# A change to a kernel

A Trainium2 kernel in raw Bass. Each change is traced through the code before it is run; then its result is given, and at the end why.

## The inputs

From the reference program:

~~~python
kernel_name = 'mk_adj_preln_d1_adj_r2_de90ef'
_drawn_inputs = setup_inputs
def setup_inputs(seed: int=0):
    np.random.seed(seed)
    _w = jnp.asarray
    def _rec_inputs():
        import jax
        import jax.numpy as jnp
        _gk = jax.random.key(seed)
        x = -0.0005207 + 1.001 * jax.random.normal(jax.random.fold_in(_gk, 1), (4096, 256), jnp.float32)
        _w = (1.0 + jnp.arange(4096, dtype=jnp.float32)) ** (-0.5)
        _w = _w / _w.mean()
        _pij = jnp.clip(0.000488281 * _w[:, None] * _w[None, :], 0.0, 1.0)
        _a = jax.random.uniform(jax.random.fold_in(_gk, 2), (4096, 4096)) < _pij
        _a = jnp.logical_or(_a, jnp.eye(4096, dtype=bool))
        _af = _a.astype(jnp.float32)
        _af = _af * jax.random.uniform(jax.random.fold_in(_gk, 3), (4096, 4096), jnp.float32, 0.05, 1)
        adj = _af
        return (x, adj)
    x, adj = _rec_inputs()
    def _L0_gnn_setup():
        import jax, jax.numpy as jnp
        import numpy as np
        N, D_IN, D_ATTN, STEPS, P_NUC, TAU = (2048, 256, 64, 2, 0.9, 1.0)
        LN_EPS = 1e-05
        def _xavier(key, shape):
            fan_in, fan_out = (shape[-2], shape[-1])
            lim = np.sqrt(6.0 / (fan_in + fan_out))
            return jax.random.uniform(key, shape, jnp.float32, -lim, lim)
        def _adj_from_feats(Xa, W1, W2, W3):
            Q = Xa @ W1
            K = Xa @ W3
            logits = Q @ W2 @ K.T / TAU
            idx = jnp.argsort(-logits, axis=1)
            vals = jnp.take_along_axis(logits, idx, axis=1)
            csum = jnp.cumsum(jax.nn.softmax(vals, axis=1), axis=1)
            k_i = jnp.sum(csum < P_NUC, axis=1) + 1
            ranks = jnp.arange(logits.shape[1])[None, :]
            keep_sorted = ranks < k_i[:, None]
            inv = jnp.argsort(idx, axis=1)
            keep = jnp.take_along_axis(keep_sorted, inv, axis=1)
            masked = jnp.where(keep, logits, -jnp.inf)
            return jax.nn.softmax(masked, axis=1)
        key = jax.random.key(seed)
        ks = jax.random.split(key, 9)
        return {'X': jax.random.normal(ks[0], (N, D_IN), jnp.float32), 'S': jax.random.uniform(ks[1], (N, N), jnp.float32), 'W1': _xavier(ks[2], (D_IN, D_ATTN)), 'W2': _xavier(ks[3], (D_ATTN, D_ATTN)), 'W3': _xavier(ks[4], (D_IN, D_ATTN)), 'U1': _xavier(ks[5], (STEPS, D_IN, D_IN)), 'U2': _xavier(ks[6], (STEPS, D_IN, D_IN)), 'U3': _xavier(ks[7], (STEPS, D_IN, D_IN)), 'gamma': jnp.ones((D_IN,), jnp.float32), 'beta': jnp.zeros((D_IN,), jnp.float32)}
    _L0_gnn_all = _L0_gnn_setup()
    _L0_gnn_in = {k: v for k, v in _L0_gnn_all.items() if k in ('W1', 'W2', 'W3', 'U1', 'U2', 'U3', 'gamma', 'beta')}
    del _L0_gnn_all
    return {'x': x, 'adj': adj, 'L0_gnn_W1': _L0_gnn_in['W1'], 'L0_gnn_W2': _L0_gnn_in['W2'], 'L0_gnn_W3': _L0_gnn_in['W3'], 'L0_gnn_U1': _L0_gnn_in['U1'], 'L0_gnn_U2': _L0_gnn_in['U2'], 'L0_gnn_U3': _L0_gnn_in['U3'], 'L0_gnn_gamma': _L0_gnn_in['gamma'], 'L0_gnn_beta': _L0_gnn_in['beta']}
def setup_inputs(seed=0):
    import zlib
    import numpy as np
    out = dict(_drawn_inputs(seed))
    spreads = {'L0_gnn_gamma': (1.0, 0.2), 'L0_gnn_beta': (0.0, 0.1)}
    factors = {}
    for name, (base, spread) in spreads.items():
        noise = np.random.default_rng([zlib.crc32(name.encode()), seed]).standard_normal(out[name].shape)
        drawn = base * np.exp(spread * noise) if base else spread * noise
        out[name] = jnp.asarray(drawn.astype(out[name].dtype))
    for name, factor in factors.items():
        out[name] = (out[name] * factor).astype(out[name].dtype)
    return out
~~~

## The kernel

This version passes the check below. Parts that the changes do not touch are left out, as marked.

~~~python
import math
import numpy as np
import concourse.bass as bass
from concourse import mybir
from contextlib import ExitStack
F32 = mybir.dt.float32
F32R = mybir.dt.float32r
BF16 = mybir.dt.bfloat16
U16 = mybir.dt.uint16
U32 = mybir.dt.uint32
ALU = mybir.AluOpType
ACT = mybir.ActivationFunctionType
AX_X = mybir.AxisListType.X
P = 128
N = 4096
D = 256
DC = D // P
DA = 64
T = N // P
LW = 1024
LCH = N // LW
BANK = 512
TB = 4
NTB = T // TB
UB = 6 * DC // TB
ROOM = 0.05
PIECE = 4
NPIECE = T // PIECE
RING = 4
GROUP = 4
NGROUP = T // GROUP
P_NUC = 0.9
EPS = 1e-5
PARTS = 4
BUFS = 3
BODY = (T - 5) // BUFS
POINTS = (2, 3)
AIMS = ((12.0, 14.0), (16.0, 16.0, 16.0, 18.0))
ROUNDS_OF_8 = (4, 6)
NSEG = 16
SEG = N // NSEG
PAD = 8
NEAR = 0.6
QUANTILE = 2.5632
DENSITY = 0.1755
FLOOR = 2.5e-4
AIM = 3.0
FADE = 0.7
EDGE = 0.02
ROUND_PASSES = 4
ROUNDS = 44
TOP = 1.0001
FAR = 1e5
SLACK = 4e-6
class Chain:
    def __init__(self, eng, sem):
        self.eng, self.sem, self.base, self.k = eng, sem, 0, 0
    def __call__(self, ins):
        self.mark(ins)
        self.wait()
    def mark(self, ins):
        ins.then_inc(self.sem, 1)
        self.k += 1
    def wait(self):
        self.eng.wait_ge(self.sem, self.base + self.k)
def build(nc, x, adj_t, W1, W2, W3, U1, U2, U3, gamma, beta, out):
    ctx = ExitStack()
    with ctx:
        def sb(name, shape, dt=F32):
            return ctx.enter_context(nc.sbuf_tensor(name, shape, dt))
        def ps(name, shape):
            return ctx.enter_context(nc.psum_tensor(name, shape, F32))
        def sem(name):
            return ctx.enter_context(nc.semaphore(name))
        h_dram = nc.dram_tensor("h_dram", [P, T, D], F32).ap()
        xa_dram = nc.dram_tensor("xa_dram", [T, P, D], F32).ap()
        q_dram = nc.dram_tensor("q_dram", [2, T, P, 2, P], F32).ap()
        nodes = sb("nodes", [P, T, D + 1])
        big = sb("big", [P, T, 2 * D])
        k_stack = sb("k_stack", [P, N], F32R)
        q_tile = sb("q_tile", [P, BUFS, 2, P], F32R)
        probs = sb("probs", [P, BUFS, N])
        dump = sb("dump", [P, N], mybir.dt.int8)
        adj_ring = sb("adj_ring", [P, RING, PIECE, P])
        scratch = sb("scratch", [P, NSEG * (SEG + PAD)])
        window = scratch[:, :].rearrange("p (k n) -> p k n", k=NSEG)
        tied = scratch[:, 0:N // 2].bitcast(BF16)
        rank = scratch[:, N // 2:N].bitcast(U16)
        xt = sb("xt", [P, 2, BANK])
        stage = sb("stage", [P, 6 * D])
        shared = sb("shared", [P, 4 * P])
        w3d = shared[:, 0:2 * P].rearrange("p (c n) -> p c n", c=DC)
        w1 = shared[:, 2 * P:3 * P].rearrange("p (c n) -> p c n", c=DC)
        w2d = shared[0:DA, 3 * P:4 * P]
        t1 = stage[0:DA, 4 * D:6 * D]
        q_parts = probs[:, 0:2, :]
        groups = [scratch[:, k * GROUP * D:(k + 1) * GROUP * D] for k in range(2)]
        u_all = sb("u_all", [P, 6, DC, D])
        ident = sb("ident", [P, P])
        gam = sb("gam", [P, D])
        bet = sb("bet", [P, D])
        xa_out = sb("xa_out", [P, 2, D])
        h_in = y_t = xa_out[:, 0, :]
        x_in = xa_out[:, 1, :]
        bn = sb("bn", [P, 6])
        ln_a = sb("ln_a", [P, T])
        rinv = sb("rinv", [P, T])
        cinv = sb("cinv", [P, T])
        ln_b, ln_c = rinv, cinv
        x_stats = stage[:, 0:6 * T].rearrange("p (t k) -> p t k", k=6)
        x_mean = stage[:, 6 * T:7 * T]
        small = sb("small", [P, 39])
        dbg = sb("dbg", [P, 10])
        part_min = sb("part_min", [P, BUFS, LCH])
        negmax = small[:, 4:7]
        rkept = small[:, 10:13]
        target = small[:, 13:14]
        thr = small[:, 14:15]
        negthr = small[:, 15:16]
        above = small[:, 16:17]
        limit = small[:, 17:18]
        kept = small[:, 18:19]
        numer = small[:, 19:20]
        ratio = small[:, 20:21]
        gap = small[:, 21:23]
        below = small[:, 23:24]
        upper = small[:, 24:25]
        way, least, most, slack = (small[:, k:k + 1] for k in (25, 32, 33, 34))
        cut, spare, floor, tie_count = (small[:, k:k + 1] for k in (35, 36, 37, 38))
        fin = small[:, 26:32]
        lo = sb("lo", [P, 2])
        hi = sb("hi", [P, 2])
        new = sb("new", [P, 3])
        reaches = sb("reaches", [P, 2], U32)
        misses = sb("misses", [P, 2], U32)
        sums = sb("sums", [P, BUFS, 2])
        points = sb("points", [P, BUFS, 3])
        minus = sb("minus", [P, 3])
        relus = sb("relus", [P, BUFS, 3])
        signs = sb("signs", [P, BUFS, 3])
        guess = sb("guess", [P, 16])
        fixed = sb("fixed", [P, 7])
        ends = sb("ends", [P, 4, 4])
        at_points = sb("at_points", [P, 3, 3])
        cand = shared[:, 0:8 * NSEG]
        cand_left = shared[:, P:P + 8 * NSEG]
        best = shared[:, 2 * P:2 * P + 8 * max(ROUNDS_OF_8)]
        best_sum = shared[:, 2 * P + 48:2 * P + 48 + 8 * max(ROUNDS_OF_8)]
        best_ok = cand_left
        cand_tied = shared[:, 3 * P:3 * P + 4 * NSEG].bitcast(BF16)
        cand_rank = shared[:, 3 * P + 64:3 * P + 64 + 4 * NSEG].bitcast(BF16)
        flag = sb("flag", [P, 32])
        flag_t = sb("flag_t", [P, 32])
        pad = sb("pad", [P, 2])
        flag_q = sb("flag_q", [P, 4])
        flag_i = sb("flag_i", [P, 1], mybir.dt.int32)
        logits = ps("logits", [P, 2, LW])
        tr = ps("tr", [P, 2, BANK])
        acc = ps("acc", [P, 2, D])
        sx = ps("sx", [P, BANK])
        x_loaded = [sem(f"x_loaded{k}") for k in range(PARTS)]
        w_loaded = sem("w_loaded")
        consts = sem("consts")
        var_ready = sem("var_ready")
        std_ready = sem("std_ready")
        affine_ready = sem("affine_ready")
        h_ready = sem("h_ready")
        h_stored = sem("h_stored")
        staged = sem("staged")
        p_tr_full = sem("p_tr_full")
        p_xt_ready = sem("p_xt_ready")
        t1_full = sem("t1_full")
        k_full = sem("k_full")
        t1_ready = sem("t1_ready")
        q_full = sem("q_full")
        kq_hi = sem("kq_hi")
        kq_done = sem("kq_done")
        q_stored = sem("q_stored")
        q_loaded = [sem(f"q_loaded{b}") for b in range(BUFS)]
        logits_full = sem("logits_full")
        logits_free = sem("logits_free")
        negmax_ready = sem("negmax_ready")
        exp_done = sem("exp_done")
# ... lines 184 to 212 left out
        def loads(u, s):
            return len(range(u % BUFS, T, BUFS)) * s
        def searched(t, s):
            return t + T * s
        def batches(t, s):
            return t * (NTB + UB) + T * NTB if s else t * NTB
        def batch_free(k):
            return k - 1 if k >= 2 else 0
        def at(t):
            return bass.ds(t, 1)
        @block.sync
        def _(sp):
# ... lines 225 to 227 left out
            def load_projections():
                sp.dma_start(w1[:, :, :], W1.rearrange("(c p) n -> p c n", p=P)).then_inc(w_loaded, 16)
                for half in range(2):
                    cols = slice(half * DA, (half + 1) * DA)
                    sp.dma_start(w3d[:, :, cols], W3.rearrange("(c p) n -> p c n", p=P)).then_inc(w_loaded, 16)
                    sp.dma_start(w2d[:, cols], W2).then_inc(w_loaded, 16)
            load_projections()
            for s in range(2):
                for j, U in enumerate((U1, U2, U3)):
                    sp.dma_start(u_all[:, 3 * s + j, :, :],
                                 U[s, :, :].rearrange("(c p) n -> p c n", p=P)).then_inc(w_loaded, 16)
# ... lines 239 to 249 left out
                def load_q(u, b):
                    sp.dma_start(q_tile[:, b, :, :].bitcast(F32), q_dram[s, at(u), :, :, :]).then_inc(q_loaded[b], 16)
                def load_adj(t, pieces):
                    for k in pieces:
                        n = t * NPIECE + (T * s * NPIECE + k)
                        if not isinstance(t, int) or n >= RING:
                            sp.wait_ge(adj_used, n + (1 - RING))
                            if s == 0:
                                sp.wait_ge(cols_added, n + (1 - RING))
                        sp.dma_start(adj_ring[:, k % RING, :, :],
                                     adj_t[at(t), :, k * PIECE:(k + 1) * PIECE, :]).then_inc(adj_loaded[k % RING], 16)
                def finish_rows(t):
                    if not isinstance(t, int) or t > 0:
                        sp.wait_ge(o_ready, t)
                        sp.dma_start(out[bass.ds(t * P - P, P), :], x_in).then_inc(o_stored, 16)
                        sp.wait_ge(o_stored, t * 16)
                    sp.dma_start(h_in.rearrange("p (a d) -> p a d", a=1), h_dram[:, at(t), :]).then_inc(hx_loaded, 16)
                    sp.dma_start(x_in, x[bass.ds(t * P, P), :]).then_inc(hx_loaded, 16)
                def tile(t, b, last=False):
                    if not last:
                        sp.wait_ge(logits_full, t * LCH + (T * s * LCH + LCH))
                        load_q(t + 3, b)
                    load_adj(t, range(RING))
                    if s == 1 and not (isinstance(t, int) and t == 0):
                        finish_rows(t - 1)
                    load_adj(t, range(RING, NPIECE))
# ... lines 276 to 310 left out
                def copy_group(g, b):
                    if s == 0:
                        pool.wait_ge(h_ready, g * GROUP + GROUP)
                    if not isinstance(g, int) or g >= 2:
                        pool.wait_ge(p_tr_full, g * 2 + (2 * NGROUP * s - 2))
                    pool.tensor_copy(groups[b].rearrange("p (j d) -> p j d", d=D),
                                     nodes[:, bass.ds(g * GROUP, GROUP), 0:D]).then_inc(staged, 1)
# ... lines 318 to 322 left out
                def add_columns(t, pieces):
                    for k in pieces:
                        pool.wait_ge(adj_loaded[k % RING], t * (16 * NPIECE // RING) + 16 * (k // RING + 1))
                        cols = big[:, k * PIECE:(k + 1) * PIECE, D:D + P]
                        pool.tensor_tensor(out=cols, in0=cols, in1=adj_ring[:, k % RING, :, :],
                                           op=ALU.add).then_inc(cols_added, 1)
                        pool.wait_ge(cols_added, t * NPIECE + (k + 1))
                if s == 0:
                    def tile(t):
                        add_columns(t, range(NPIECE))
                else:
                    pool.wait_ge(big_ready, T)
                    def tile(t):
                        if not isinstance(t, int) or t > 0:
                            pool.wait_ge(xt_used, batches(t, s))
                        pool.tensor_copy(stage[:, 0:2 * D].rearrange("p (a d) -> p a d", a=1), big[:, at(t), :]).then_inc(copied, 1)
                        pool.tensor_copy(stage[:, 2 * D:3 * D].rearrange("p (a d) -> p a d", a=1), nodes[:, at(t), 0:D]).then_inc(copied, 1)
# ... lines 340 to 343 left out
        def _(act):
# ... lines 345 to 351 left out
            for s in range(2):
                def transposed(g):
                    for c in range(DC):
                        act.wait_ge(p_tr_full, g * 2 + (2 * NGROUP * s + c + 1))
                        act.activation(xt[:, c, :], tr[:, c, :], ACT.Copy).then_inc(p_xt_ready, 1)
                def project(g, last=False):
                    act.wait_ge(t1_full, g + (NGROUP * s + 1))
                    act.activation(t1, logits[0:DA, 0, BANK:2 * BANK], ACT.Copy).then_inc(t1_ready, 1)
                    act.wait_ge(k_full, g + (NGROUP * s + 1))
                    act.activation(k_stack[:, bass.ds(g * BANK, BANK)], logits[:, 0, 0:BANK], ACT.Copy).then_inc(kq_hi, 1)
                    if not last:
                        transposed(g + 1)
                    act.wait_ge(q_full, g + (NGROUP * s + 1))
                    act.activation(q_parts[:, 0, bass.ds(g * BANK, BANK)].bitcast(F32R), logits[:, 1, 0:BANK],
                                   ACT.Copy).then_inc(kq_hi, 1)
# ... lines 367 to 370 left out
                def search_pass(t, b, k):
# ... lines 372 to 384 left out
                    elif k == 1:
# ... lines 386 to 396 left out
                        q.mark(act.activation(point0, spread, ACT.Identity, scale=2.0, bias=lead))
                        q(act.activation(points[:, b, 0:1], spread, ACT.Exp, scale=2.0, bias=lead))
                        q.mark(act.activation(minus[:, 0:1], points[:, b, 0:1], ACT.Copy, scale=-1.0))
                        q.mark(act.activation(next1, root, ACT.Identity, scale=-2 * P_NUC / DENSITY, bias=point0))
                        q(act.activation(next2, root, ACT.Identity, scale=-4 * P_NUC / DENSITY, bias=point0))
                    elif k % 2 == 0:
                        act.wait_ge(passes_done, done)
                        act.activation(dump[:, :], probs[:, b, :], ACT.Relu, bias=minus[:, e:e + 1],
                                       accum_out=relus[:, b, e:e + 1]).then_inc(passes_done, 1)
                    else:
                        act.wait_ge(passes_done, done)
                        act.activation(dump[:, :], probs[:, b, :], ACT.Sign, bias=minus[:, e:e + 1],
                                       accum_out=signs[:, b, e:e + 1]).then_inc(passes_done, 1)
                        if e < 2:
                            log_next = (next1, next2)[e]
                            act.wait_ge(passes_done, done + 1)
                            q(act.activation(left, signs[:, b, e:e + 1], ACT.Identity, scale=0.5, bias=fixed[:, 2 + e + 3 * s:3 + e + 3 * s]))
                            q(act.activation(gain, left, ACT.Identity, scale=points[:, b, e:e + 1], bias=relus[:, b, e:e + 1]))
                            if e == 0:
                                q.mark(act.activation(next2, gain, ACT.Identity, scale=rate, bias=next2))
                            q(act.activation(left, gain, ACT.Identity, scale=rate, bias=log_next))
                            q(act.activation(left, left, ACT.Relu, scale=-1.0, bias=fixed[:, 4:5]))
                            q(act.activation(points[:, b, e + 1:e + 2], left, ACT.Exp, scale=-1.0, bias=fixed[:, 4:5]))
                            q.mark(act.activation(minus[:, e + 1:e + 2], points[:, b, e + 1:e + 2], ACT.Copy, scale=-1.0))
                        if e == POINTS[s] - 1:
                            if e < 2:
# ... lines 423 to 428 left out
                def to_sbuf(t, k):
                    act.wait_ge(tr_full, batches(t, s) + (k + 1))
                    act.wait_ge(xt_used, batches(t, s) + batch_free(k))
                    act.activation(xt[:, k % 2, :], tr[:, k % 2, :], ACT.Copy).then_inc(xt_ready, 1)
                def inverse_std(t):
                    act.wait_ge(var2_ready, t + 1)
                    act.activation(fin[:, 1:2], fin[:, 0:1], ACT.Ln).then_inc(log_done, 1)
                    act.wait_ge(log_done, t + 1)
                    act.activation(fin[:, 2:3], fin[:, 1:2], ACT.Exp, scale=-0.5).then_inc(rstd_ready, 1)
# ... lines 438 to 481 left out
                def transpose_group(g, b):
                    pe.wait_ge(staged, g + (NGROUP * s + 1))
                    if not isinstance(g, int) or g > 0:
                        pe.wait_ge(p_xt_ready, g * 2 + NGROUP * s * 2)
                    for c in range(DC):
                        for j in range(GROUP):
                            ins = nc.tensor.transpose(tr[:, c, j * P:(j + 1) * P],
                                                      groups[b][:, j * D + c * P:j * D + (c + 1) * P], ident[:, :])
                        ins.then_inc(p_tr_full, 1)
# ... lines 491 to 514 left out
                def logit_rows(t, b, nth, parts=range(LCH)):
                    pe.wait_ge(q_loaded[b], nth * 16 + loads(b, s) * 16)
                    for k in parts:
                        n = t * LCH + (T * s * LCH + k)
                        if not isinstance(t, int) or n >= 2:
                            pe.wait_ge(logits_free, n - 1)
                        for j in range(LW // BANK):
                            cols = slice(k * LW + j * BANK, k * LW + (j + 1) * BANK)
                            o = logits[:, k % 2, j * BANK:(j + 1) * BANK]
                            nc.tensor.matmul(o, q_tile[:, b, 0, :], k_stack[:, cols], start=True, stop=False)
                            ins = nc.tensor.matmul(o, q_tile[:, b, 1, :], k_stack[:, cols], start=False, stop=True)
                        ins.then_inc(logits_full, 1)
                def adj_piece(t, k):
                    if k == 0:
                        pe.wait_ge(sx_read, t + T * s)
                    width = D + 1 if s == 0 else 2 * D
                    src = nodes if s == 0 else big
                    pe.wait_ge(adj_loaded[k % RING],
                               t * (16 * NPIECE // RING) + (T * s * NPIECE // RING + k // RING + 1) * 16)
                    for c in range(PIECE):
                        ch = k * PIECE + c
                        ins = nc.tensor.matmul(sx[:, 0:width], adj_ring[:, k % RING, c, :], src[:, ch, 0:width],
                                               start=ch == 0, stop=ch == T - 1)
                    ins.then_inc(adj_used, 1)
                def batch(t, k, block_of):
                    pe.wait_ge(xt_ready, batches(t, s) + batch_free(k))
                    for j in range(TB):
                        ins = nc.tensor.transpose(tr[:, k % 2, j * P:(j + 1) * P], block_of(k, j), ident[:, :])
                    ins.then_inc(tr_full, 1)
                def attend(t, b, logits_of=None):
                    def block_of(k, j):
                        return probs[:, b, (k * TB + j) * P:(k * TB + j + 1) * P]
                    pe.wait_ge(masked, t + (T * s + 1))
                    batch(t, 0, block_of)
                    if not isinstance(t, int) or t + s > 0:
                        pe.wait_ge(xa_ready, t + T * s)
                    if s and not (isinstance(t, int) and t == 0):
                        pe.wait_ge(y_read, t)
                    for k in range(NTB):
                        if k + 1 < NTB:
                            batch(t, k + 1, block_of)
                        adj_piece(t, k)
                        pe.wait_ge(xt_ready, batches(t, s) + (k + 1))
                        for j in range(TB):
                            ch = k * TB + j
                            ins = nc.tensor.matmul(acc[:, 0, :], xt[:, k % 2, j * P:(j + 1) * P], nodes[:, ch, 0:D],
                                                   start=ch == 0, stop=ch == T - 1)
                        ins.then_inc(xt_used, 1)
                        if logits_of is not None and k in (NTB // 2, NTB - 2):
                            half = (k - NTB // 2) // (NTB // 2 - 2) * 2
                            logit_rows(t + 3, b, logits_of, range(half, half + 2))
                def u_products(t):
                    def block_of(k, j):
                        n = (k - NTB) * TB + j
                        return stage[:, n * P:(n + 1) * P]
                    pe.wait_ge(copied, t * 2 + 2)
                    pe.wait_ge(sx_read, t + (T + 1))
                    pe.wait_ge(xa_ready, t + (T + 1))
                    batch(t, NTB, block_of)
                    for k in range(NTB, NTB + UB):
                        if k + 1 < NTB + UB:
                            batch(t, k + 1, block_of)
                        pe.wait_ge(xt_ready, batches(t, s) + (k + 1))
                        for j in range(TB):
                            n = (k - NTB) * TB + j
                            ins = nc.tensor.matmul(acc[:, 1, :], xt[:, k % 2, j * P:(j + 1) * P],
                                                   u_all[:, n // DC, n % DC, :], start=n == 0, stop=n == UB * TB - 1)
                        ins.then_inc(xt_used, 1)
                def tile(t, b, nth):
                    left = T - t if isinstance(t, int) else T
                    attend(t, b, nth + 1 if left > 3 else None)
                    if s:
                        u_products(t)
                logit_rows(0, 0, 1)
                logit_rows(1, 1, 1)
                logit_rows(2, 2, 1)
                tile(0, 0, 1)
                tile(1, 1, 1)
                with pe.Fori(0, BODY) as i:
                    for k in range(2, BUFS + 2):
                        tile(i * BUFS + k, k % BUFS, i + (k // BUFS + 1))
                for t in range(T - 3, T):
                    tile(t, t % BUFS, t // BUFS + 1)
        @block.vector
        def _(dve):
            v = nc.vector
            seq = Chain(dve, dve_seq)
            def carry_wait():
                v.tensor_copy(pad[:, 1:2], pad[:, 0:1])
            def variance(mean, var, half, stat):
                v.tensor_tensor(mean, stat(1), stat(4), ALU.add)
                v.tensor_tensor(half, stat(1), stat(4), ALU.subtract)
                seq(v.tensor_tensor(var, stat(2), stat(5), ALU.add))
                v.tensor_scalar(mean, mean, 0.5, None, ALU.mult)
                v.tensor_scalar(var, var, 1.0 / D, EPS, ALU.mult, ALU.add)
                seq(v.scalar_tensor_tensor(out=half, in0=half, scalar=0.25, in1=half, op0=ALU.mult, op1=ALU.mult))
                return v.tensor_tensor(var, var, half, ALU.add)
            v.memset(flag[:, :], 0.0)
            v.memset(dbg[:, :], 0.0)
            v.memset(ends[:, 1, :], TOP)
            v.memset(fixed[:, 0:1], FLOOR)
            v.memset(fixed[:, 4:5], TOP / 2 - 0.5)
            v.memset(fixed[:, 1:2], math.log(2 / (DENSITY * N)))
            v.memset(fixed[:, 2:3], AIMS[0][0] + N / 2)
            v.memset(fixed[:, 3:4], AIMS[0][1] + N / 2)
            v.memset(fixed[:, 5:6], AIMS[1][0] + N / 2)
            v.memset(fixed[:, 6:7], AIMS[1][1] + N / 2)
            seq(v.memset(pad[:, :], 0.0))
            for k in range(PARTS):
                dve.wait_ge(x_loaded[k], 16)
                with dve.Fori(k * T // PARTS, (k + 1) * T // PARTS) as t:
                    v.bn_stats(x_stats[:, at(t), :].rearrange("p a d -> p (a d)"),
                               nodes[:, at(t), 0:D].rearrange("p a d -> p (a d)")).then_inc(dve_seq, 1)
            seq.base, seq.k = T + 1, 0
            dve.wait_ge(dve_seq, T + 1)
            variance(x_mean, ln_a[:, :], ln_b[:, :], lambda k: x_stats[:, :, k]).then_inc(var_ready, 1)
            dve.wait_ge(std_ready, 1)
            seq(v.reciprocal(ln_c[:, :], ln_b[:, :]))
            seq(v.tensor_tensor(ln_b[:, :], ln_c[:, :], ln_c[:, :], ALU.mult))
            seq(v.tensor_tensor(ln_b[:, :], ln_b[:, :], ln_a[:, :], ALU.mult))
            seq(v.tensor_scalar(ln_b[:, :], ln_b[:, :], -0.5, 1.5, ALU.mult, ALU.add))
            seq(v.tensor_tensor(ln_a[:, :], ln_c[:, :], ln_b[:, :], ALU.mult))
            seq(v.tensor_tensor(ln_b[:, :], x_mean, ln_a[:, :], ALU.mult))
            v.tensor_scalar(ln_b[:, :], ln_b[:, :], -1.0, None, ALU.mult).then_inc(affine_ready, 1)
            def renew():
                seq.wait()
                dve.sem_clear(dve_seq)
                seq.base, seq.k = 0, 0
            renew()
            for s in range(2):
                with dve.Fori(0, NGROUP) as g:
                    kcols = bass.ds(g * BANK, BANK)
                    dve.wait_ge(kq_hi, g * 2 + (NGROUP * s * 2 + 1))
                    v.tensor_tensor(k_stack[DA:P, kcols], logits[DA:P, 0, 0:BANK], k_stack[DA:P, kcols].bitcast(F32),
                                    ALU.subtract).then_inc(kq_done, 1)
                    dve.wait_ge(kq_hi, g * 2 + (NGROUP * s * 2 + 2))
                    v.tensor_tensor(q_parts[:, 1, kcols].bitcast(F32R), logits[:, 1, 0:BANK], q_parts[:, 0, kcols],
                                    ALU.subtract).then_inc(kq_done, 1)
                def evacuate(t, b, parts=range(LCH)):
                    for k in parts:
                        dve.wait_ge(logits_full, t * LCH + (T * s * LCH + k + 1))
                        v.tensor_scalar(probs[:, b, k * LW:(k + 1) * LW], logits[:, k % 2, :], -1.0, None, ALU.mult,
                                        ALU.min, accum_out=part_min[:, b, k:k + 1]).then_inc(logits_free, 1)
                    if LCH - 1 in parts:
                        dve.wait_ge(logits_free, t * LCH + (T * s + 1) * LCH)
                        v.tensor_reduce(negmax[:, b:b + 1], part_min[:, b, :], AX_X, ALU.min).then_inc(negmax_ready, 1)
                def finish(t):
                    dve.wait_ge(xt_used, batches(t + 1, 1))
                    dve.wait_ge(hx_loaded, (t + 1) * 32)
                    v.tensor_tensor(y_t, acc[:, 1, :], h_in, ALU.add).then_inc(y_read, 1)
                    dve.wait_ge(y_read, t + 1)
                    seq(v.bn_stats(bn[:, :], y_t))
                    variance(fin[:, 4:5], fin[:, 0:1], fin[:, 3:4], lambda k: bn[:, k:k + 1]).then_inc(var2_ready, 1)
                def finish_rest(t):
                    dve.wait_ge(rstd_ready, t + 1)
                    v.tensor_tensor(x_in, x_in, bet[:, :], ALU.add)
                    seq(v.tensor_scalar(fin[:, 3:4], fin[:, 2:3], fin[:, 2:3], fin[:, 0:1], ALU.mult, ALU.mult))
                    seq(v.tensor_scalar(fin[:, 3:4], fin[:, 3:4], -0.5, 1.5, ALU.mult, ALU.add))
                    seq(v.tensor_scalar(fin[:, 3:4], fin[:, 3:4], fin[:, 2:3], None, ALU.mult))
                    seq(v.tensor_scalar(y_t, y_t, fin[:, 4:5], fin[:, 3:4], ALU.subtract, ALU.mult))
                    seq(v.tensor_tensor(y_t, y_t, gam[:, :], ALU.mult))
                    v.tensor_tensor(x_in, y_t, x_in, ALU.add).then_inc(o_ready, 1)
                def signed_sums(b, q):
                    n = POINTS[s]
                    t, excess, over = points[:, b, 0:n], at_points[:, 0, 0:n], at_points[:, 1, 0:n]
                    z = sums[:, b, 0:1]
                    v.tensor_scalar(target, z, P_NUC, None, ALU.mult)
                    v.tensor_scalar(slack, z, 1 - P_NUC * (1 + SLACK), None, ALU.mult)
                    v.tensor_scalar(ends[:, 2, n:n + 1], z, 1 - P_NUC, None, ALU.mult)
                    v.tensor_scalar(ends[:, 3, n:n + 1], z, -P_NUC, None, ALU.mult)
                    q(v.tensor_scalar(excess, signs[:, b, 0:n], 0.5, N / 2, ALU.mult, ALU.add))
                    q(v.tensor_tensor(excess, excess, t, ALU.mult))
                    q(v.tensor_tensor(excess, relus[:, b, 0:n], excess, ALU.add))
                    q(v.tensor_scalar(excess, excess, target, None, ALU.subtract))
                    q(v.tensor_scalar(over, excess, 0.0, None, ALU.is_ge))
                def upper_end(b, q):
                    n = POINTS[s]
                    t, excess, over = points[:, b, 0:n], at_points[:, 0, 0:n], at_points[:, 1, 0:n]
                    v.scalar_tensor_tensor(out=ends[:, 1, 0:n], in0=over, scalar=2.0, in1=t, op0=ALU.mult, op1=ALU.add)
                    q(v.scalar_tensor_tensor(out=ends[:, 3, 0:n], in0=over, scalar=-FAR, in1=excess, op0=ALU.mult, op1=ALU.add))
                    v.tensor_reduce(hi[:, 0:1], ends[:, 1, 0:n + 1], AX_X, ALU.min)
                    q(v.tensor_reduce(hi[:, 1:2], ends[:, 3, 0:n + 1], AX_X, ALU.max))
                def lower_end(b, q):
                    n = POINTS[s]
                    t, excess, over, under = points[:, b, 0:n], at_points[:, 0, 0:n], at_points[:, 1, 0:n], at_points[:, 2, 0:n]
                    v.tensor_scalar(ends[:, 0, n:n + 1], sums[:, b, 0:1], 0.99 * (1 - P_NUC) / N, None, ALU.mult)
                    v.tensor_tensor(ends[:, 0, 0:n], over, t, ALU.mult)
                    q(v.tensor_scalar(under, excess, 0.0, None, ALU.is_lt))
                    q(v.scalar_tensor_tensor(out=ends[:, 2, 0:n], in0=under, scalar=FAR, in1=excess, op0=ALU.mult, op1=ALU.add))
                    v.tensor_reduce(lo[:, 0:1], ends[:, 0, 0:n + 1], AX_X, ALU.max)
                    q(v.tensor_reduce(lo[:, 1:2], ends[:, 2, 0:n + 1], AX_X, ALU.min))
                def between(q, aim):
                    v.scalar_tensor_tensor(out=numer, in0=lo[:, 0:1], scalar=-aim, in1=lo[:, 1:2], op0=ALU.mult, op1=ALU.subtract)
                    q(v.tensor_tensor(gap, hi[:, 0:2], lo[:, 0:2], ALU.subtract))
                    v.reciprocal(ratio, gap[:, 1:2])
                    v.tensor_scalar(least, lo[:, 0:1], 1.0005, None, ALU.mult)
                    v.tensor_scalar(most, hi[:, 0:1], 0.9995, None, ALU.mult)
                    q(v.tensor_tensor(way, numer, gap[:, 0:1], ALU.mult))
                    q(v.tensor_scalar(way, way, ratio, lo[:, 0:1], ALU.mult, ALU.add))
                    q(v.tensor_scalar(new[:, 0:1], way, least, most, ALU.max, ALU.min))
                def place_cut(point, q):
                    v.tensor_scalar(new[:, 0:1], hi[:, 0:1], 0.9995, point, ALU.mult, ALU.min)
                    q(v.scalar_tensor_tensor(out=spare, in0=hi[:, 0:1], scalar=NEAR * 8 * ROUNDS_OF_8[s], in1=hi[:, 1:2],
                                             op0=ALU.mult, op1=ALU.add))
                    q(v.tensor_scalar(spare, spare, 0.0, hi[:, 0:1], ALU.is_ge, ALU.mult))
                    q(v.tensor_tensor(cut, spare, new[:, 0:1], ALU.max))
                def to_ends(q):
                    v.tensor_scalar(reaches[:, :], new[:, 1:2].to_broadcast([P, 2]), 0.0, None, ALU.is_ge)
                    q(v.tensor_scalar(misses[:, :], new[:, 1:2].to_broadcast([P, 2]), 0.0, None, ALU.is_lt))
                    carry_wait()
                    v.copy_predicated(lo[:, :], reaches[:, :], new[:, 0:2])
                    q(v.copy_predicated(hi[:, :], misses[:, :], new[:, 0:2]))
                def find_cut(b, q):
                    signed_sums(b, q)
                    upper_end(b, q)
                    if s == 0:
                        place_cut(points[:, b, 2:3], q)
                        return
                    lower_end(b, q)
                    between(q, AIMS[1][2])
                    whole = probs[:, b, :].rearrange("p (k n) -> p k n", k=NSEG)
                    q(v.scalar_tensor_tensor(out=window[:, :, 0:SEG], in0=whole, scalar=new[:, 0:1],
                                             in1=whole, op0=ALU.is_ge, op1=ALU.mult, accum_out=new[:, 2:3]))
                    q(v.tensor_tensor(new[:, 1:2], new[:, 2:3], target, ALU.subtract))
                    to_ends(q)
                    between(q, AIMS[1][3])
                    place_cut(new[:, 0:1], q)
                def next_point(q, edge=EDGE):
                    v.scalar_tensor_tensor(out=numer, in0=lo[:, 0:1], scalar=-AIM, in1=lo[:, 1:2], op0=ALU.mult, op1=ALU.subtract)
                    q(v.tensor_tensor(gap, hi[:, 0:2], lo[:, 0:2], ALU.subtract))
                    v.reciprocal(ratio, gap[:, 1:2])
                    v.tensor_tensor(way, numer, gap[:, 0:1], ALU.mult)
                    v.scalar_tensor_tensor(out=least, in0=gap[:, 0:1], scalar=edge, in1=lo[:, 0:1], op0=ALU.mult, op1=ALU.add)
                    q(v.scalar_tensor_tensor(out=most, in0=gap[:, 0:1], scalar=1 - edge, in1=lo[:, 0:1], op0=ALU.mult, op1=ALU.add))
                    q.mark(v.tensor_scalar(way, way, ratio, lo[:, 0:1], ALU.mult, ALU.add))
                    v.tensor_scalar(lo[:, 1:2], lo[:, 1:2], FADE, None, ALU.mult)
                    v.tensor_scalar(hi[:, 1:2], hi[:, 1:2], FADE, None, ALU.mult)
                    q.wait()
                    q(v.tensor_scalar(new[:, 0:1], way, least, most, ALU.max, ALU.min))
                def weigh(b, q, edge=EDGE):
                    q(v.scalar_tensor_tensor(out=scratch[:, 0:N], in0=probs[:, b, :], scalar=new[:, 0:1],
                                             in1=probs[:, b, :], op0=ALU.is_ge, op1=ALU.mult, accum_out=new[:, 2:3]))
                    mass = new[:, 2:3].to_broadcast([P, 2])
                    v.tensor_scalar(reaches[:, :], mass, target, None, ALU.is_ge)
                    v.tensor_scalar(misses[:, :], mass, target, None, ALU.is_lt)
                    q(v.tensor_tensor(new[:, 1:2], new[:, 2:3], target, ALU.subtract))
                    carry_wait()
                    v.copy_predicated(lo[:, :], reaches[:, :], new[:, 0:2])
                    q(v.copy_predicated(hi[:, :], misses[:, :], new[:, 0:2]))
                    next_point(q, edge)
                def isolate(b, q):
                    rounds = ROUNDS_OF_8[s]
                    whole = probs[:, b, :].rearrange("p (k n) -> p k n", k=NSEG)
                    q(v.scalar_tensor_tensor(out=window[:, :, 0:SEG], in0=whole, scalar=cut, in1=whole,
                                             op0=ALU.is_lt, op1=ALU.mult, accum_out=below))
                    v.tensor_scalar(ratio, below, slack, -FAR, ALU.is_le, ALU.mult)
                    v.tensor_tensor(upper, sums[:, b, 0:1], below, ALU.subtract)
                    for k in range(NSEG - 1):
                        v.max(cand[:, 8 * k:8 * k + 8], window[:, k, 0:SEG])
                    q(v.max(cand[:, 8 * NSEG - 8:], window[:, NSEG - 1, 0:SEG]))
                    v.tensor_tensor(upper, upper, ratio, ALU.add)
                    v.reduce_max(floor, cand[:, 7::8], AX_X)
                    left = cand
                    for r in range(rounds):
# ... lines 779 to 782 left out
                    found, csum, ok = (x[:, 0:8 * rounds] for x in (best, best_sum, best_ok))
                    q(v.tensor_tensor_scan(csum, found, found, upper, ALU.add, ALU.max))
                    q(v.scalar_tensor_tensor(out=ok, in0=csum, scalar=target, in1=found, op0=ALU.is_ge, op1=ALU.mult))
                    q(v.reduce_max(thr, ok, AX_X))
                    v.tensor_scalar(negthr, thr, -1.0, None, ALU.mult)
                    if s == 0:
                        v.tensor_scalar(ratio, thr, floor, 2.0, ALU.is_le, ALU.mult)
                        q(v.tensor_scalar(cand_left[:, :], cand[:, :], thr, None, ALU.is_equal, ALU.add, accum_out=tie_count))
                        q(v.tensor_scalar(flag[:, 0:1], tie_count, 1.5, ratio, ALU.is_ge, ALU.add))
                        return
                    v.tensor_scalar(flag[:, 0:1], thr, floor, None, ALU.is_le)
                    v.tensor_scalar(cand_tied[:, :], cand[:, :], thr, None, ALU.is_equal)
                    q(v.tensor_scalar(ok, found, thr, None, ALU.is_equal))
                    q(v.scalar_tensor_tensor(out=ok, in0=csum, scalar=target, in1=ok, op0=ALU.is_lt, op1=ALU.mult,
                                             accum_out=tie_count))
                    v.tensor_scalar(limit, tie_count, 1.5, None, ALU.add)
                    v.scalar_tensor_tensor(out=cand_left[:, :], in0=cand[:, :], scalar=thr, in1=cand[:, :], op0=ALU.is_ge, op1=ALU.mult)
                    q(v.tensor_tensor_scan(cand_rank[:, :], cand_tied[:, :], cand_tied[:, :], 0.0, ALU.add, ALU.max))
                    q(v.scalar_tensor_tensor(out=cand_tied[:, :], in0=cand_rank[:, :], scalar=limit, in1=cand_tied[:, :],
                                             op0=ALU.is_gt, op1=ALU.mult))
                    q(v.scalar_tensor_tensor(out=cand_left[:, :], in0=cand_tied[:, :], scalar=negthr, in1=cand_left[:, :],
                                             op0=ALU.mult, op1=ALU.add))
                    for k in range(NSEG):
                        q.mark(v.match_replace(window[:, k, 0:SEG + PAD], cand_left[:, 8 * k:8 * k + 8], window[:, k, 0:SEG + PAD], 0.0))
                    q.wait()
                def settle(b, q):
                    q(v.scalar_tensor_tensor(out=scratch[:, 0:N], in0=probs[:, b, :], scalar=hi[:, 0:1],
                                             in1=probs[:, b, :], op0=ALU.is_lt, op1=ALU.mult, accum_out=below))
                    q.mark(v.tensor_tensor(upper, sums[:, b, 0:1], below, ALU.subtract))
                    q(v.max(best[:, 0:8], scratch[:, 0:N]))
                    q(v.tensor_tensor_scan(best_sum[:, 0:8], best[:, 0:8], best[:, 0:8], upper, ALU.add, ALU.max))
                    v.tensor_copy(best_ok[:, 8:9], best[:, 7:8])
                    q(v.scalar_tensor_tensor(out=best_ok[:, 0:8], in0=best_sum[:, 0:8], scalar=target, in1=best[:, 0:8],
                                             op0=ALU.is_ge, op1=ALU.mult))
                    q(v.reduce_max(thr, best_ok[:, 0:9], AX_X))
                    v.tensor_scalar(negthr, thr, -1.0, None, ALU.mult)
                    q(v.scalar_tensor_tensor(out=best_sum[:, 0:8], in0=best[:, 0:8], scalar=thr, in1=best[:, 0:8],
                                             op0=ALU.is_gt, op1=ALU.mult, accum_out=above))
                    q(v.tensor_tensor(above, above, upper, ALU.add))
                def any_flag(q):
                    q(v.transpose(flag_t[:, :], flag[:, :]))
                    q(v.reduce_max(flag_q[:, 0:1], flag_t[:, :], AX_X))
                    v.tensor_copy(flag_q[0:32, 1:2], flag_q[32:64, 0:1])
                    v.tensor_copy(flag_q[0:32, 2:3], flag_q[64:96, 0:1])
                    q(v.tensor_copy(flag_q[0:32, 3:4], flag_q[96:128, 0:1]))
                    q(v.reduce_max(flag_i[0:32, :], flag_q[0:32, :], AX_X))
                    carry_wait()
                    return dve.value_load(flag_i[0:1, 0:1], min_val=0, max_val=9)
                def ties(b, q):
                    v.reciprocal(ratio, thr)
                    q(v.tensor_scalar(tied, probs[:, b, :], thr, None, ALU.is_equal))
                    q(v.tensor_scalar(numer, target, above, ratio, ALU.subtract, ALU.mult))
                    q(v.tensor_tensor_scan(rank, tied, tied, 0.0, ALU.add, ALU.max))
                    v.tensor_scalar(limit, numer, 1.0, 1.5, ALU.add, ALU.max)
                    q(v.scalar_tensor_tensor(out=flag[:, 0:1], in0=numer, scalar=-ROOM, in1=rank[:, N - 1:N],
                                             op0=ALU.add, op1=ALU.is_gt))
                def drop_ties(b, q):
                    q(v.scalar_tensor_tensor(out=tied, in0=rank, scalar=limit, in1=tied, op0=ALU.is_ge, op1=ALU.mult))
                    q(v.scalar_tensor_tensor(out=probs[:, b, :], in0=tied, scalar=negthr, in1=probs[:, b, :],
                                             op0=ALU.mult, op1=ALU.add))
                def again(b):
                    rnd = Chain(dve, round_seq)
                    next_point(rnd)
                    for n in range(ROUND_PASSES):
                        weigh(b, rnd, edge=0.5 if n == ROUND_PASSES - 2 else EDGE)
                    settle(b, rnd)
                    ties(b, rnd)
                    any_flag(rnd)
                    dve.sem_clear(round_seq)
                def resolve(b, q):
                    q(v.tensor_tensor(dbg[:, s:s + 1], dbg[:, s:s + 1], flag[:, 0:1], ALU.add))
                    for ii, xx in enumerate((cut, below, slack, thr, floor, target, upper)):
                        q(v.scalar_tensor_tensor(out=dbg[:, 2 + ii:3 + ii], in0=flag[:, 0:1], scalar=xx, in1=dbg[:, 2 + ii:3 + ii], op0=ALU.mult, op1=ALU.max))
                    if s == 0:
                        lower_end(b, q)
                    v.tensor_copy(new[:, 0:1], cut)
                    q(v.tensor_tensor(upper, sums[:, b, 0:1], below, ALU.subtract))
                    q(v.tensor_tensor(new[:, 1:2], upper, target, ALU.subtract))
                    to_ends(q)
                    v.memset(new[:, 0:1], TOP)
                    q(v.tensor_scalar(new[:, 1:2], target, -1.0, None, ALU.mult))
                    q(v.copy_predicated(hi[:, :], reaches[:, :], new[:, 0:2]))
                    again(b)
                    with dve.If(dve.value_load(flag_i[0:1, 0:1], min_val=0, max_val=9) > 0):
                        with dve.Fori(0, ROUNDS):
                            with dve.If(dve.value_load(flag_i[0:1, 0:1], min_val=0, max_val=9) > 0):
                                again(b)
                    drop_ties(b, q)
                    if s:
                        whole = probs[:, b, :].rearrange("p (k n) -> p k n", k=NSEG)
                        v.memset(window[:, :, SEG:], 0.0)
                        q(v.scalar_tensor_tensor(out=window[:, :, 0:SEG], in0=whole, scalar=thr, in1=whole,
                                                 op0=ALU.is_lt, op1=ALU.mult))
                def read_adj_product(t, first):
                    dve.wait_ge(adj_used, (t + 1) * NPIECE + T * s * NPIECE)
                    if s == 0:
                        seq.mark(v.tensor_tensor(big[:, at(t), 0:D].rearrange("p a d -> p (a d)"), sx[:, 0:D],
                                            nodes[:, at(t), 0:D].rearrange("p a d -> p (a d)"), ALU.add))
                        v.tensor_scalar(rinv[:, at(t)], sx[:, D:D + 1], 1.0, 1e-12, ALU.add, ALU.max)\
                            .then_inc(sx_read, 1)
                        return
                    if not first:
                        dve.wait_ge(xt_used, batches(t, s))
                    seq(v.tensor_tensor(stage[:, 3 * D:5 * D], sx[:, :],
                                        big[:, at(t), :].rearrange("p a d -> p (a d)"), ALU.add))
                    seq(v.tensor_scalar(stage[:, 3 * D:4 * D], stage[:, 3 * D:4 * D], rinv[:, at(t)], None, ALU.mult))
                    v.tensor_scalar(stage[:, 4 * D:5 * D], stage[:, 4 * D:5 * D], cinv[:, at(t)], None, ALU.mult)\
                        .then_inc(sx_read, 1)
                def mask(t, b):
                    isolate(b, seq)
                    with dve.If(any_flag(seq) > 0):
                        tie = Chain(dve, tie_seq)
                        resolve(b, tie)
                        dve.sem_clear(tie_seq)
                    if s == 0:
                        seq(v.scalar_tensor_tensor(out=probs[:, b, :], in0=probs[:, b, :], scalar=thr, in1=probs[:, b, :],
                                                   op0=ALU.is_ge, op1=ALU.mult, accum_out=kept))
                    else:
                        whole = probs[:, b, :].rearrange("p (k n) -> p k n", k=NSEG)
                        seq(v.scalar_tensor_tensor(out=whole, in0=whole, scalar=1.0, in1=window[:, :, 0:SEG],
                                                   op0=ALU.mult, op1=ALU.subtract, accum_out=kept))
                    v.reciprocal(rkept[:, b:b + 1], kept).then_inc(masked, 1)
                def choose(t, b):
                    dve.wait_ge(search_done, searched(t + 1, s))
                    find_cut(b, seq)
                    mask(t, b)
                def tile(t, b):
                    early = t if isinstance(t, int) else T
                    left = T - t if isinstance(t, int) else T
                    if s and early >= 1:
                        finish(t - 1)
                    if left > 1:
                        choose(t + 1, (b + 1) % BUFS)
                    if s and early >= 1:
                        finish_rest(t - 1)
                    if left > 3:
                        dve.wait_ge(tr_full, batches(t, s) + NTB)
                        evacuate(t + 3, b)
                    read_adj_product(t, early == 0)
                    renew()
                if s:
                    v.memset(window[:, :, SEG:], 0.0)
# ... lines 925 to 947 left out
def kernel(x, adj, L0_gnn_W1, L0_gnn_W2, L0_gnn_W3, L0_gnn_U1, L0_gnn_U2, L0_gnn_U3, L0_gnn_gamma, L0_gnn_beta):
    import concourse.bacc as bacc
    from concourse.bass_utils import run_bass_kernel_spmd
    def arr(a):
        return np.ascontiguousarray(np.asarray(a))
# ... lines 953 to 961 left out
    args = [nc.dram_tensor(n, a.shape, mybir.dt.from_np(a.dtype), kind="ExternalInput").ap()
            for n, a in arrays.items()]
    out = nc.dram_tensor("out_dram", (N, D), F32, kind="ExternalOutput").ap()
# ... lines 965 to 968 left out
~~~

## The check

Each version is built for the chip and then run in the instruction-level simulator with its race detector on. The run must end, and the outputs must be finite and agree with the reference within bounds. A version can fail by a data race, a semaphore race, a deadlock, NaN or inf, wrong values, a read of memory that it has not written, or a refusal by the build. The simulator fills memory that was never written with NaN and refuses most reads of bytes that still belong to an earlier tile. The race detector takes semaphore waits and drains, with what follows from them, as order. Queue order serves between TensorE's matmuls and transposes, except in the row-tile case below; on another engine it does not order a compute instruction's write after an earlier compute instruction's read, whatever the distance. It also counts as data races, when nothing orders them, two engines on one PSUM bank and 32-partition quadrant, reads included; two matmuls from different row tiles of one tiling mode into one bank and quadrant; and two Pool instructions in which different Q7 cores both read or both write the same 16 partitions, the cores being counted from each operand's start partition. A wait on an engine's compute instruction covers its earlier compute instructions. Most reads of SBUF or PSUM bytes last written under another tensor's name are refused, padding included.

## Change 1, to the kernel above

~~~diff
--- before.py
+++ after.py
@@ -110,7 +110,7 @@
         x_stats = stage[:, 0:6 * T].rearrange("p (t k) -> p t k", k=6)
         x_mean = stage[:, 6 * T:7 * T]
         small = sb("small", [P, 39])
-        dbg = sb("dbg", [P, 10])
+        dbg = sb("dbg", [P, 30])
         part_min = sb("part_min", [P, BUFS, LCH])
         negmax = small[:, 4:7]
         rkept = small[:, 10:13]
@@ -851,7 +851,7 @@
                     dve.sem_clear(round_seq)
                 def resolve(b, q):
                     q(v.tensor_tensor(dbg[:, s:s + 1], dbg[:, s:s + 1], flag[:, 0:1], ALU.add))
-                    for ii, xx in enumerate((cut, below, slack, thr, floor, target, upper)):
+                    for ii, xx in enumerate([cut, below, slack, thr, floor, target, hi[:, 0:1], lo[:, 0:1]]+[points[:, b, kk:kk+1] for kk in range(3)]+[relus[:, b, kk:kk+1] for kk in range(3)]+[new[:, 0:1], new[:, 2:3], lo[:, 1:2]]):
                         q(v.scalar_tensor_tensor(out=dbg[:, 2 + ii:3 + ii], in0=flag[:, 0:1], scalar=xx, in1=dbg[:, 2 + ii:3 + ii], op0=ALU.mult, op1=ALU.max))
                     if s == 0:
                         lower_end(b, q)
~~~

### Trace

1. Hunk 1 widens SBUF tensor `dbg` from `[P, 10]` to `[P, 30]`. Hunk 2, in `resolve`, replaces a 7-entry tuple with a list. It drops `upper` and adds `hi[:, 0:1]`, `lo[:, 0:1]`, `points[:, b, 0..2]`, `relus[:, b, 0..2]`, `new[:, 0:1]`, `new[:, 2:3]` and `lo[:, 1:2]`. Each entry is one chained `scalar_tensor_tensor` on `tie_seq`.

2. Indices: 6 kept + 2 + 3 + 3 + 3 = 17 entries, so `ii` runs 0..16 and `dbg[:, 2 + ii:3 + ii]` covers columns 2..18. The first writes column 2, the middle one (ii=8, `points` 0) column 10, the last column 18. Width 30 holds them, and `v.memset(dbg[:, :], 0.0)` initialises all 30 before the first read. The first `seq` wait after the memsets covers it.

3. Space: large tensors give nodes 32896, big 65536, k_stack 16384, q_tile 3072, probs 49152, dump 4096, adj_ring 8192, scratch 16896, xt 4096, stage 6144, shared 2048, u_all 12288, ident 512, gam and bet 2048, xa_out 2048: 225408 bytes. The small tensors after the change add 24+384+156+120+48+44+144+192+256+28 = 1396, total 226804. Before it the total was 226724. That already exceeds the 208 KiB quoted after descriptor scratch, so this build evidently does not apply that reservation in full. The active 224 KiB is 229376, 2572 bytes above the total, or about 2200 with each small tensor rounded to 32 bytes, from which whatever this build does reserve still goes off. Growth of 80 bytes likely fits.

4. Operand legality: each scalar is a `[P, 1]` fp32 SBUF slice starting at partition 0, as are in0, in1 and out. All are in one quadrant; nothing lies in PSUM. `points` and `relus` are `[P, BUFS, 3]`, so `kk` up to 2 is in range.

5. Ordering on the Vector queue: does an added read collide with a neighbouring write? Each read sits in `q(...)`, which increments and waits. The following `v.tensor_copy(new[:, 0:1], cut)` and `lower_end` writes of `lo` come after the last wait. `tie_seq` gains 17-7 = 10 increments, matched by `self.k`, and `dve.sem_clear(tie_seq)` still follows the chain's waits.

6. Against ScalarE: `points` and `relus` of buffer b are ACT outputs. `choose` first does `dve.wait_ge(search_done, searched(t + 1, s))`, and `signed_sums` already reads both after it. ACT's next search on the same buffer serves a tile three later, whose logits `evacuate` writes only after this resolve on the same engine. For choose of tile 5 (b=2), tile 8 is evacuated later. The search code is partly left out, but this buffer rotation orders the reuse. `minus`, which is shared across buffers, is not read.

7. Are the new values written in pass s=1? `POINTS[1]` is 3, so the three points and relus are produced. `lower_end` and `upper_end` write `lo` and `hi`; `find_cut` writes `new[:, 2:3]` through `accum_out`, `new[:, 1:2]` next, and `place_cut` writes `new[:, 0:1]`. All are waited on. Everything is initialised.

8. In pass s=0? `find_cut` returns after `place_cut`, which writes `new[:, 0:1]`; `hi` comes from `upper_end`, and `points` 2 is read there already. But `lower_end(b, q)` stands after the debug loop, so on the first s=0 resolve `lo[:, 0:1]` and `lo[:, 1:2]` have no printed writer. `new[:, 2:3]` is first written in `weigh`. `relus[:, b, 2:3]` has none either, since `POINTS[0]` is 2. A first-pass resolve would therefore read unwritten bytes, a G failure.

9. Is that branch executed? It is under `with dve.If(any_flag(seq) > 0)`. For s=0 a flag needs two exactly equal candidates at `thr`, or `thr <= floor`: a segment's eighth candidate reaching `thr`, a cut misplaced beyond 32 candidates, or `below <= slack`. With values spread over 4096 fp32 entries, ties at the threshold are rare. About a dozen entries over 16 segments rarely put eight in one. A misplaced cut depends on the data of 4096 rows. The kernel's cut fit uses `AIMS[0]` 12 and 14 against 32 slots, with wide margin. The additions `new[:, 2:3]` and the third relu are second-pass quantities, which suggests flags occur there.

10. Results: `dbg` feeds no printed computation, so output values stay the same. The riskiest access is `lo[:, 0:1]` read in s=0 ahead of `lower_end`; only the untaken `dve.If(any_flag(seq) > 0)` closes it. The forecast is a pass, with an unwritten read as the considerable alternative if any first-pass tile is flagged.

Verdict before the run: it passes the check (chance of passing: 60 in 100).

### Result

The version read memory that it had not written, or went out of bounds.

~~~text
RuntimeError: Attempt to read data for sbuf tensor lo (id: 29) accessed memory that's uninitialized
~~~

## Trying a fix

Step 8 found this fault; the message's uninitialized `lo` is its `lo[:, 0:1]`, so step 9's first-pass branch ran. Moving the `s == 0` call of `lower_end` ahead supplies real brackets; `new[:, 2:3]` and `relus[:, b, 2:3]`, also named there, need initial values.

~~~diff
--- before.py
+++ after.py
@@ -620,4 +620,6 @@
             v.memset(fixed[:, 5:6], AIMS[1][0] + N / 2)
             v.memset(fixed[:, 6:7], AIMS[1][1] + N / 2)
+            v.memset(new[:, 2:3], 0.0)
+            v.memset(relus[:, :, 2:3], 0.0)
             seq(v.memset(pad[:, :], 0.0))
             for k in range(PARTS):
@@ -851,9 +853,9 @@
                     dve.sem_clear(round_seq)
                 def resolve(b, q):
+                    if s == 0:
+                        lower_end(b, q)
                     q(v.tensor_tensor(dbg[:, s:s + 1], dbg[:, s:s + 1], flag[:, 0:1], ALU.add))
                     for ii, xx in enumerate([cut, below, slack, thr, floor, target, hi[:, 0:1], lo[:, 0:1]]+[points[:, b, kk:kk+1] for kk in range(3)]+[relus[:, b, kk:kk+1] for kk in range(3)]+[new[:, 0:1], new[:, 2:3], lo[:, 1:2]]):
                         q(v.scalar_tensor_tensor(out=dbg[:, 2 + ii:3 + ii], in0=flag[:, 0:1], scalar=xx, in1=dbg[:, 2 + ii:3 + ii], op0=ALU.mult, op1=ALU.max))
-                    if s == 0:
-                        lower_end(b, q)
                     v.tensor_copy(new[:, 0:1], cut)
                     q(v.tensor_tensor(upper, sums[:, b, 0:1], below, ALU.subtract))
~~~

The 17 debug reads now all follow a writer: `lower_end` fills both columns of `lo`, and the memsets cover the third relu and the mass column. `lower_end` needs only values that `signed_sums` left and does not touch `new` or `hi`. The memsets precede the first `seq` wait, long before ScalarE writes `relus`. No space or semaphore is added. The remaining risk is an ordering in left-out search code, which weighs little. Chance of passing: 90 in 100.

The patched version passed the check.

The earlier failure shows that the first-pass branch is entered, so the run confirms that all 17 debug reads there find written memory; whether the second pass enters it is not shown. It was not run on a chip. The patch cures the `lo` fault: first-pass records hold real bracket ends. The memsets only quiet the check for the other two operands, and no run tested them alone. In the first pass `new[:, 2:3]` holds filler until `weigh` first runs and then the last mass of an earlier resolve, never one of the tile being recorded; the third relu is filler throughout that pass. "`lower_end` needs only values that `signed_sums` left" is false: it also reads `points` and `sums`. That ScalarE writes `relus` later leans partly on left-out lines.

## Why change 1 failed

The rule is the checker's: a Vector instruction may not read memory never written. Before the change, the seven recorded values had writers in `signed_sums`, `place_cut` and `isolate` in both passes, and `lower_end` ran before `to_ends` used its result. On a chip (not run), the stale bytes would reach only `dbg`, which no printed line of the algorithm reads. As far as the printed code shows, only the checker objects.

The trace in hindsight. Step 8 found the exact read and the missing writer. Step 9 then dismissed it: "Is that branch executed?" was answered from rough rarity, with no estimate over the rows. One row is enough: `any_flag` reduces `flag` over all 128 partitions, for each of 32 tiles, so 4096 rows each had to stay clear of a tie, of `thr <= floor`, and of `below <= slack`.

The inference that second-pass quantities in the list "suggests flags occur there" had no support. The printed code pointed the other way: `resolve` carries `if s == 0: lower_end(b, q)`, and `dbg[:, s:s + 1]` counts flags in both passes, so the code provides for entering the branch in the first pass. Step 10's claim that the "untaken" `If` closes the read rested on that assumption alone.

The other unwritten reads named in step 8, `new[:, 2:3]` and `relus[:, b, 2:3]`, follow from the printed code, though no run stopped on them; the patched version initialises both. The space sum of 226804 bytes recounts correctly.

To carry over. When debug reads are added to a rare fallback branch, check each operand's writer separately for every compile-time pass and before the read's exact place in the branch. Treat a data-dependent branch that any one of thousands of rows can trigger as taken unless the code excludes it.
